# A change to a kernel

A Trainium2 kernel in raw Bass. Each change is traced through the code before it is run; then its result is given, and at the end why.

## The inputs

From the reference program:

~~~python
kernel_name = 'mk_flamingo_gated_d1_seqx_r8_79acd5'
~~~

The reference program's inputs, by name, type and shape:

~~~text
x: float32 [2, 512, 128]
ctx_1024: float32 [2, 154, 128]
g_xattn: float32 [1]
g_ffn: float32 [1]
L0_xattn_Wq: float32 [128, 128]
L0_xattn_Wk: float32 [128, 128]
L0_xattn_Wv: float32 [128, 128]
L0_xattn_Wo: float32 [128, 128]
L0_ffn_Wr: float32 [128, 8]
L0_ffn_W1: float32 [8, 128, 512]
L0_ffn_b1: float32 [8, 512]
L0_ffn_W2: float32 [8, 512, 128]
L0_ffn_b2: float32 [8, 128]
~~~

## The kernel

This version passes the check below. Parts that the changes do not touch are left out, as marked.

~~~python
from contextlib import ExitStack
import concourse.bass as bass
from concourse import mybir
F32 = mybir.dt.float32
F32R = mybir.dt.float32r
BF16 = mybir.dt.bfloat16
F16 = mybir.dt.float16
U32 = mybir.dt.uint32
ALU = mybir.AluOpType
ACT = mybir.ActivationFunctionType
AX = mybir.AxisListType
P = 128
B, S, D = 2, 512, 128
C = 154
H, HD = 16, 8
T = B * S
NT = T // P
QT = S // P
C1 = C - P
CP = P + 32
Q1 = S - P
E, F = 8, 512
FC = F // P
TOPK = 2
CAP = max(1, int(T * 1.25 / E))
SLOTS = TOPK * CAP
ST = -(-SLOTS // P)
LAST = SLOTS - (ST - 1) * P
ROW = 132
SCALE = float(HD) ** -0.5
NEG = -1e30
EPS = 1e-5
FAR = 8192.0
OW = HD + 1
NG = 4 * B
VW = 32
SPLIT_FIRST = 4
PRODUCTS = ((0, 0), (0, 1), (1, 0))
PARTS = 3
def groups_of_heads(qt):
    if qt == 0:
        return [(4 * n, 4, P) for n in range(4)]
    return [(0, 3, C), (3, 3, C), (6, 3, C), (9, 3, C), (12, 2, C), (14, 2, C)]
def build(nc, x, ctxT, gx, gf, wqT, wkT, wvT, woT, wr, w1, b1T, w2, b2T, out):
    with ExitStack() as stack:
        def sb(name, shape, dt=F32):
            return stack.enter_context(nc.sbuf_tensor(name, shape, dt))
        def psum(name, shape, dt=F32):
            return stack.enter_context(nc.psum_tensor(name, shape, dt))
        def sem(name):
            return stack.enter_context(nc.semaphore(name))
        slots = nc.dram_tensor("slots", (E * SLOTS, ROW), F32, kind="Internal").ap()
        results = nc.dram_tensor("results", (TOPK * T, D), F32, kind="Internal").ap()
        X = sb("X", [P, NT, D])
        CT = sb("CT", [P, B, P + 4 * 32])
        WQ, WK, WV, WO = (sb(n, [P, D]) for n in ("WQ", "WK", "WV", "WO"))
        WR = sb("WR", [P, E])
# ... lines 58 to 61 left out
        G = sb("G", [P, 2])
# ... lines 63 to 69 left out
        minus_one = sb("minus_one", [P, 1])
        pack_q = sb("pack_q", [P, 2, 4, 4, 4, HD], F32R)
        mask_q = sb("mask_q", [P, 4, P], BF16)
        mask_k0 = sb("mask_k0", [P, P], BF16)
# ... lines 74 to 99 left out
        k1 = shared[:, B * H * C:B * H * C + B * 4 * P].rearrange("p (b i j k) -> p b i j k", b=B, i=4, j=4)
        vs = sb("vs", [P, 2 * B, H, PARTS, HD], BF16)
        v0 = sb("v0", [P, B, H, VW], BF16)
        v1 = sb("v1", [P, B, 4, 4, VW], BF16)
        top = sb("top", [P, B, QT, H])
        top2 = sb("top2", [P, QT, H, 4 * HD], BF16)
        p0_all = sb("p0_all", [P, 2 * 4 * S])
        p0 = p0_all[:, :].rearrange("p (t j q) -> p t j q", t=2, j=4)
# ... lines 108 to 116 left out
        inv = sb("inv", [P, NG, QT, 4])
        attn = sb("attn", [P, QT, 4, 4, HD])
        attnT = CT[:, :, :].rearrange("p b k -> p (b k)")
        gate = sb("gate", [P, 2])
# ... lines 121 to 140 left out
        w1_part = w1_all[:, :].rearrange("p (e w f) -> p e w f", e=E, w=2)
        w2_low = sb("w2_low", [P, SPLIT_FIRST, 2, FC, D], F32R)
        w2_high = q_pack_all[:, 0:(E - SPLIT_FIRST) * 2 * FC * D].rearrange(
            "p (e w c d) -> p e w c d", e=E - SPLIT_FIRST, w=2, c=FC)
        def w1_whole(e):
            return W1[:, e % 2] if e < SPLIT_FIRST else w_late[:, e - SPLIT_FIRST, 0]
        def w2_whole(e):
            return W2[:, e % 2] if e < SPLIT_FIRST else w_late[:, e - SPLIT_FIRST, 1].rearrange(
                "p (c d) -> p c d", c=FC)
        def w2_part(e):
            return w2_low[:, e] if e < SPLIT_FIRST else w2_high[:, e - SPLIT_FIRST]
        y = p1[:, :, :].rearrange("p t (n d) -> p t n d", d=D)
        gelu_first = sb("gelu_first", [P, 1])
        yT = sb("yT", [P, 2, ST * P])
        result_of = sb("result_of", [P, E, ST], U32)
        yk = xn_all[:, :].rearrange("p (n k d) -> p n k d", k=TOPK, n=NT)
        fin = X
        sc = psum("sc", [P, 4, 512])
        sc1 = psum("sc1", [P, 512])
        av = psum("av", [P, 512])
        turn = [psum(f"turn{n}", [P, 512]) for n in range(2)]
        x_in = [sem(f"x_in{b}") for b in range(B)]
        ctx_in, ctx_rep, wk_in, wv_in, wq_in, wo_in, small_in = (
            sem(n) for n in ("ctx_in", "ctx_rep", "wk_in", "wv_in", "wq_in", "wo_in", "small_in"))
        w_in = [sem(f"w_in{e}") for e in range(E)]
        pool_step = sem("pool_step")
        zero_ready = sem("zero_ready")
        consts1, consts2, consts3 = sem("consts1"), sem("consts2"), sem("consts3")
        laid = sem("laid")
        vec_step = sem("vec_step")
        var_ready, rstd_ready, xn_ready = sem("var_ready"), sem("rstd_ready"), sem("xn_ready")
        kv_ps, kT_ready, v_copied, v_ready = (sem(n) for n in ("kv_ps", "kT_ready", "v_copied", "v_ready"))
        minus_ready, k_packed_ps, k_packed = sem("minus_ready"), sem("k_packed_ps"), sem("k_packed")
        q_packed_ps, q_packed = sem("q_packed_ps"), sem("q_packed")
        kT_split, kTr_first, kTr_ready, k_ready = sem("kT_split"), sem("kTr_first"), sem("kTr_ready"), sem("k_ready")
        xnT_ps, xnT_ready, q_ps, q_high, q_ready = (
            sem(n) for n in ("xnT_ps", "xnT_ready", "q_ps", "q_high", "q_ready"))
        turn_full, turn_free = sem("turn_full"), sem("turn_free")
        top_ready, pack_raw_ready, pack_ready = sem("top_ready"), sem("pack_raw_ready"), sem("pack_ready")
        sc_full, sc_free, pv_done = sem("sc_full"), sem("sc_free"), sem("pv_done")
        p_low, p1_low = sem("p_low"), sem("p1_low")
        oT_ready = sem("oT_ready")
        w_high, w_split, w_late_split = sem("w_high"), sem("w_split"), sem("w_late_split")
        fold_made = sem("fold_made")
        cleared, v_part, v_left = sem("cleared"), sem("v_part"), sem("v_left")
        gate_ready = sem("gate_ready")
        rows_ready = sem("rows_ready")
        onehot_ready, slot_ready = sem("onehot_ready"), sem("slot_ready")
        diff_ready, ediff_ready = sem("diff_ready"), sem("ediff_ready")
        sent = sem("sent")
        xs_in = [sem(f"xs_in{e}") for e in range(E)]
        xsT_high = sem("xsT_high")
        xsT_ps, xsT_ready = sem("xsT_ps"), sem("xsT_ready")
        h_ps, h_ready, h_split = sem("h_ps"), sem("h_ready"), sem("h_split")
        yT_ps, yT_ready, y_ps, y_ready = sem("yT_ps"), sem("yT_ready"), sem("y_ps"), sem("y_ready")
        back = [sem(f"back{n}") for n in range(2)]
        padded, result_rows = sem("padded"), sem("result_rows")
        yk_in = [sem(f"yk_in{n}") for n in range(4)]
        weights_ready, second_ready = sem("weights_ready"), sem("second_ready")
        fin_ready, stored = sem("fin_ready"), sem("stored")
        x_d = x.rearrange("(n p) d -> p n d", p=P)
        out_d = out.rearrange("(n p) d -> p n d", p=P)
        res_d = results.rearrange("(n p k) d -> p n (k d)", p=P, k=TOPK)
        blocks = ((0, QT), (QT, QT + 2), (QT + 2, NT))
        LATER = [(1, 0), (2, 0), (1, 1), (2, 1), (1, 2), (2, 2), (1, 3), (1, 4), (2, 3), (2, 4)]
        NPIECES = 4
        BESIDE = [(6, 0, 1), (7, 0, 2), (8, 0, 3)]
        BEHIND = [(5, 0, 0), (8, 0, 4)]
        maxima_todo = [(b, qt, *h) for b in range(B) for i in range(4) for qt in range(QT)
                       for h in groups_of_heads(qt) if h[0] // 4 == i]
        shares = (7, 4, 6, 6, 6, 5, 5, 5)
        maxima_first = maxima_todo[:shares[0]]
        FIRST_HEADS = 6
        def maxima_beside(g, n):
            todo = maxima_todo[sum(shares[:g + 1]):sum(shares[:g + 2])]
            cut = (0, 1, 2, 3, None)
            return todo[cut[n]:cut[n + 1]]
        turns = shares[0] * ["maximum"] + [("pack", 0)]
        for g in range(NG + 2):
            turns += ["maximum" for n in range(3) for _ in maxima_beside(g, n)]
            turns += [("fold", g - 2)] if g >= 2 else []
            turns += ["maximum" for _ in maxima_beside(g, 3)]
            turns += ["after" for when, _, _ in BESIDE if when == g]
            turns += [("pack", g + 1)] if g + 1 < NG else []
            turns += ["after" for when, _, _ in BEHIND if when == g]
        def fold_use(g):
            return sum(t[0] != "pack" for t in turns[:turns.index(("fold", g)) + 1])
        block = stack.enter_context(nc.Block())
        @block.sync
        def _(sp):
            sp.dma_start(X[:, 0:QT, :], x_d[:, 0:QT, :]).then_inc(x_in[0], 16)
            sp.dma_start(CT[:, :, 0:C], ctxT[:, :, 0:C]).then_inc(ctx_in, 16)
            sp.dma_start(CT[:, :, C:CP], ctxT[:, :, 0:CP - C]).then_inc(ctx_in, 16)
            sp.dma_start(X[:, QT:NT, :], x_d[:, QT:NT, :]).then_inc(x_in[1], 16)
            sp.dma_start(WV[:, :], wvT).then_inc(wv_in, 16)
            sp.wait_ge(zero_ready, 1)
            sp.dma_start(slots.rearrange("(p n) r -> p n r", p=P),
                         slot0[:, :].unsqueeze(1).to_broadcast([P, E * SLOTS // P, ROW])).then_inc(laid, 16)
            sp.dma_start(results.rearrange("(p n) d -> p n d", p=P),
                         zeros[:, :].unsqueeze(1).to_broadcast([P, TOPK * T // P, D])).then_inc(laid, 16)
            sp.dma_start(G[:, 0:1], gx.partition_broadcast(P)).then_inc(small_in, 16)
            sp.dma_start(G[:, 1:2], gf.partition_broadcast(P)).then_inc(small_in, 16)
            sp.dma_start(WR[:, :], wr).then_inc(small_in, 16)
            sp.dma_start(B1[:, :, :], b1T).then_inc(small_in, 16)
            sp.dma_start(WO[:, :], woT).then_inc(wo_in, 16)
            sp.dma_start(B2[:, :], b2T).then_inc(wo_in, 16)
            for e in range(E):
                if 2 <= e < SPLIT_FIRST:
                    sp.wait_ge(w_split, e - 1)
                if e == SPLIT_FIRST:
                    sp.wait_ge(p_low, 2 * NG)
                sp.dma_start(w1_whole(e), w1[e]).then_inc(w_in[e], 16)
                sp.dma_start(w2_whole(e), w2[e].rearrange("(c p) d -> p c d", p=P)).then_inc(w_in[e], 16)
            sp.wait_ge(sent, 16 * NT * TOPK)
            for e in range(E):
                full = slots[e * SLOTS:e * SLOTS + (ST - 1) * P, :].rearrange("(n p) r -> p n r", p=P)
                sp.dma_start(xs[:, e, 0:ST - 1, :], full).then_inc(xs_in[e], 16)
                sp.dma_start(xs[0:LAST, e, ST - 1, :],
                             slots[e * SLOTS + (ST - 1) * P:(e + 1) * SLOTS, :]).then_inc(xs_in[e], 16)
            for n in range(2):
                sp.wait_ge(back[n], 16 * E // 2 * ST)
            n = NT // NPIECES
            for c in range(NPIECES):
                sp.dma_start(yk[:, n * c:n * c + n].rearrange("p n k d -> p n (k d)"),
                             res_d[:, n * c:n * c + n, :]).then_inc(yk_in[c], 16)
            for c in range(NPIECES):
                sp.wait_ge(fin_ready, c + 1)
                sp.dma_start(out_d[:, n * c:n * c + n, :], fin[:, n * c:n * c + n, :]).then_inc(stored, 16)
            sp.wait_ge(stored, 16 * NPIECES)
        @block.gpsimd
        def _(pool):
            steps = [0]
            def step(ins):
                steps[0] += 1
                ins.then_inc(pool_step, 1)
                pool.wait_ge(pool_step, steps[0])
# ... lines 277 to 284 left out
            step(pool.affine_select(out=head_mask[:, :, :], in_=head_mask[:, :, :], compare_op=ALU.is_ge,
                                    fill=0.0, base=0, pattern=[[-HD, 4], [-32, 4]], channel_multiplier=1))
            pool.affine_select(out=head_mask[:, :, :], in_=head_mask[:, :, :], compare_op=ALU.is_ge,
                               fill=0.0, base=HD - 1, pattern=[[HD, 4], [32, 4]],
                               channel_multiplier=-1).then_inc(consts1, 1)
            step(pool.memset(minus_raw[:, :, :], 0.0))
            step(pool.affine_select(out=minus_raw[:, :, :], in_=minus_raw[:, :, :], compare_op=ALU.not_equal,
                                    fill=-1.0, base=-3 * HD, pattern=[[-32, 4], [-1, 2]],
                                    channel_multiplier=1))
            def packing(dst, part_of):
                for pair, part in enumerate(part_of):
                    m = dst[:, part, :, :, pair, :]
                    last = pool.affine_select(out=m, in_=m, compare_op=ALU.not_equal, fill=1.0, base=0,
                                              pattern=[[-HD, 4], [-32, 4], [-1, HD]], channel_multiplier=1)
                return last
            def root(tiles, n):
                pool.wait_ge(var_ready, n)
                nc.gpsimd.tensor_tensor(rstd[:, slice(*tiles)], mean_var[:, slice(*tiles), 1],
                                        half[:, slice(*tiles)], ALU.pow).then_inc(rstd_ready, 1)
# ... lines 304 to 316 left out
            pool.wait_ge(cleared, 2)
            step(pool.memset(v0[:, :, :, PARTS * HD:PARTS * HD + 1], 1.0))
            for j in range(4):
                step(pool.memset(v1[32 * j:32 * j + C1, :, :, j, PARTS * HD:PARTS * HD + 1], 1.0))
            step(pool.memset(block_mask[:, :], 1.0))
            step(pool.affine_select(out=block_mask[:, :], in_=block_mask[:, :], compare_op=ALU.is_ge,
# ... lines 323 to 325 left out
            def keys_for_max(b, h0):
                pool.tensor_tensor(kTr[:, b, h0:H],
                                   kT_part[:, 0, b, 0:C].unsqueeze(1).to_broadcast([P, H - h0, C]),
                                   head_mask[:, :, :].rearrange("p i j -> p (i j)")[:, h0:H].unsqueeze(2)
                                   .to_broadcast([P, H - h0, C]), ALU.mult).then_inc(kTr_ready, 1)
# ... lines 331 to 342 left out
            for b in range(B):
                pool.wait_ge(v_part, b + 1)
                pool.tensor_tensor(v_rest[:, b].rearrange("p b (h d) -> p b h d", h=H),
                                   v_rest[:, 1 - b].rearrange("p b (h d) -> p b h d", h=H),
                                   vs[:, :, :, b, :], ALU.subtract).then_inc(v_left, 1)
                pool.tensor_tensor(k1[:, b], k_pack[:, :, b, P:CP].unsqueeze(2).to_broadcast([P, 4, 4, 32]),
                                   block_mask[:, :].unsqueeze(1).unsqueeze(3).to_broadcast([P, 4, 4, 32]),
                                   ALU.mult).then_inc(k_ready, 1)
            step(pool.memset(fold[:, :, :], 0.0))
            for part in range(PARTS + 1):
                cols = fold[:, :, 0:HD] if part < PARTS else fold[:, :, HD:OW]
                step(pool.affine_select(out=cols, in_=cols, compare_op=ALU.not_equal, fill=1.0,
                                        base=-HD * part, pattern=[[-32, 4], [-1, HD if part < PARTS else 1]],
                                        channel_multiplier=1))
            pool.memset(upto[:, :], 1.0).then_inc(fold_made, 1)
# ... lines 358 to 371 left out
            def split_weights(n):
                e = n // 2
                pool.wait_ge(w_in[e], 32)
                w, part = ((w1_whole(e), w1_part[:, e]), (w2_whole(e), w2_part(e)))[n % 2]
                step(pool.tensor_copy(part[:, 0], w))
                last = pool.tensor_tensor(part[:, 1], w, part[:, 0], ALU.subtract)
                if n % 2:
                    last.then_inc(w_split, 1)
# ... lines 380 to 413 left out
        def _(act):
            act.dma_start(WK[:, :], wkT).then_inc(wk_in, 16)
            act.dma_start(WQ[:, :], wqT).then_inc(wq_in, 16)
            act.wait_ge(kv_ps, 1)
            act.activation(kT[:, :, :], sc1[:, 0:B * CP], ACT.Copy).then_inc(kT_ready, 1)
            def turned_rows(b):
                act.wait_ge(xnT_ps, b + 1)
                act.activation(xnT[:, b, :], sc[:, b, :], ACT.Copy).then_inc(xnT_ready, 1)
            def high_queries(b):
                act.wait_ge(q_ps, b + 1)
                act.activation(qT[:, 0, b, :], sc[:, 2 + b, :], ACT.Copy).then_inc(q_high, 1)
            def packing(n):
                act.wait_ge(pack_raw_ready, n + 1)
                act.activation((pack_k, pack_q)[n][:, :, :, :, :, :], pack_raw[:, n], ACT.Copy).then_inc(pack_ready, 1)
            turned_rows(0)
            packing(0)
            high_queries(0)
            act.wait_ge(minus_ready, 1)
            for i in range(4):
                act.wait_ge(k_packed_ps, i + 1)
                act.activation(k_pack[:, i], (sc1, av)[i % 2][:, 0:B * CP].rearrange("p (b k) -> p b k", b=B),
                               ACT.Identity, bias=minus_one[:, :]).then_inc(k_packed, 1)
            def split_values(part):
                if part:
                    act.wait_ge(v_left, part)
                else:
                    act.wait_ge(v_copied, 1)
                act.activation(vs[:, :, :, part, :],
                               v_rest[:, (part + 1) % 2].rearrange("p b (h d) -> p b h d", h=H),
                               ACT.Copy).then_inc(v_part, 1)
            turned_rows(1)
            packing(1)
            act.wait_ge(kv_ps, 2)
            act.activation(v_rest[:, 1].rearrange("p b d -> p (b d)"), av[:, :],
                           ACT.Copy).then_inc(v_copied, 1)
            split_values(0)
            high_queries(1)
            def pack(g):
                act.wait_ge(q_packed_ps, g + 1)
                act.activation(q_pack[:, g % 4, g // 4, :], turn[turns.index(("pack", g)) % 2][:, :],
                               ACT.Copy).then_inc(q_packed, 1)
            act.wait_ge(k_packed, 4)
            pack(0)
            split_values(1)
            act.wait_ge(small_in, 64)
            act.activation(gate[:, :], G[:, :], ACT.Tanh).then_inc(gate_ready, 1)
            def high_weights(e):
                act.wait_ge(w_in[e], 32)
                act.activation(w1_part[:, e, 0], w1_whole(e), ACT.Copy)
                act.activation(w2_part(e)[:, 0], w2_whole(e), ACT.Copy).then_inc(w_high, 1)
            def copy_values(g):
                act.wait_ge(pv_done, g + 1)
                if g >= 2:
                    act.wait_ge(turn_full, fold_use(g - 2))
                act.activation(oT[:, g % 2, :], av[:, :], ACT.Copy).then_inc(oT_ready, 1)
            for g in range(NG):
                t = g % 2
                if g >= 2:
                    act.wait_ge(p_low, 2 * g - 2)
                    act.wait_ge(p1_low, g - 1)
                    act.wait_ge(pv_done, g - 1)
                for pair in range(2):
                    heads = slice(2 * pair, 2 * pair + 2)
                    act.wait_ge(sc_full, 3 * g + pair + 1)
                    act.activation(p0[:, t, heads, :], sc[:, heads, :], ACT.Exp, scale=SCALE)
                    act.activation(p0_part[:, t, 0, heads, :], sc[:, heads, :], ACT.Exp,
                                   scale=SCALE).then_inc(sc_free, 1)
                if g + 1 < NG:
                    pack(g + 1)
                if g >= 1:
                    copy_values(g - 1)
                act.wait_ge(sc_full, 3 * g + 3)
                act.activation(p1[:, t, :], sc1[:, 0:Q1], ACT.Exp, scale=SCALE)
                act.activation(p1_part[:, t, 0, :], sc1[:, 0:Q1], ACT.Exp, scale=SCALE).then_inc(sc_free, 1)
                if g == 0:
                    split_values(2)
            copy_values(NG - 1)
            for e in range(SPLIT_FIRST, E):
                high_weights(e)
            for k, (t0, t1) in enumerate(blocks):
                act.wait_ge(diff_ready, k + 1)
                act.activation(ediff[:, t0:t1], diff[:, t0:t1], ACT.Exp).then_inc(ediff_ready, 1)
            def high_rows(e):
                act.wait_ge(xsT_ps, e + 1)
                if e >= 2:
                    act.wait_ge(h_ps, FC * (e - 1))
                act.activation(xsT[:, e % 2, 0, :], turn[e % 2][:, 0:SLOTS], ACT.Copy).then_inc(xsT_high, 1)
            def add_bias(e):
                act.wait_ge(yT_ps, e + 1)
                if e >= 2:
                    act.wait_ge(y_ps, e - 1)
                act.activation(yT[:, e % 2, 0:SLOTS], (sc1, av)[e % 2][:, 0:SLOTS], ACT.Identity,
                               bias=B2[:, e:e + 1]).then_inc(yT_ready, 1)
            act.activation(gelu_first[:, :], G[:, 0:1], ACT.Gelu)
            act.wait_ge(wo_in, 32)
            high_rows(0)
            for e in range(E):
                if e + 1 < E:
                    high_rows(e + 1)
                if e >= 2:
                    act.wait_ge(h_split, 2 * e - 2)
                else:
                    act.wait_ge(w_late_split, E - SPLIT_FIRST)
                for c in range(FC):
                    act.wait_ge(h_ps, FC * e + c + 1)
                    act.activation(hT[:, e % 2, c, :], sc[:, c, 0:SLOTS], ACT.Gelu,
                                   bias=B1[:, e, c:c + 1]).then_inc(h_ready, 1)
                if e:
                    add_bias(e - 1)
            add_bias(E - 1)
            n = NT // NPIECES
            act.wait_ge(weights_ready, 1)
            for c in range(NPIECES):
                act.wait_ge(yk_in[c], 16)
                for t in range(n * c, n * c + n):
                    last = act.activation(yk[:, t, 1, :], yk[:, t, 1, :], ACT.Copy, scale=weight[:, t, 1:2])
                last.then_inc(second_ready, 1)
        @block.tensor
        def _(pe):
            uses, full = [0], [0]
            occupied = [None, None]
            def bank(reader=None):
                n = uses[0] % 2
                uses[0] += 1
                if occupied[n]:
                    pe.wait_ge(*occupied[n])
                if reader is None:
                    full[0] += 1
                    reader = (turn_free, full[0])
                occupied[n] = reader
                return turn[n]
            pe.wait_ge(ctx_in, 32)
            pe.wait_ge(wk_in, 16)
            pe.matmul(sc1[:, 0:B * CP], WK[:, :], CT[:, :, 0:CP], start=True, stop=True).then_inc(kv_ps, 1)
            def queries(b):
                pe.wait_ge(xnT_ready, b + 1)
                pe.matmul(sc[:, 2 + b, :], WQ[:, :], xnT[:, b, :], start=True, stop=True).then_inc(q_ps, 1)
            def turn_rows(b):
                pe.wait_ge(xn_ready, b + 1)
                for t in range(QT):
                    mm = pe.transpose(sc[:, b, t * P:t * P + P], xn[:, QT * b + t, :], identf[:, :])
                mm.then_inc(xnT_ps, 1)
            pe.wait_ge(wq_in, 16)
# ... lines 557 to 584 left out
            def pack_dims(b, i, ps):
                for part in range(2):
                    pe.matmul(ps, pack_q[:, part, i].rearrange("p j s d -> p (j s d)"), qT[:, part, b, :],
                              start=(part == 0), stop=False, skip_group_check=True)
            def pack_maxima(i, ps):
                for t in range(QT):
                    mm = pe.matmul(ps[:, t * P:t * P + P],
                                   top2[:, t, 4 * i:4 * i + 4, :].rearrange("p j s -> p (j s)"), identb[:, :],
                                   start=False, stop=True, skip_group_check=True)
                return mm
            def scores(g, pair):
                b, i = divmod(g, 4)
                pe.wait_ge(q_packed, g + 1)
                if g:
                    pe.wait_ge(sc_free, 3 * g - 2 + pair)
                for j in (2 * pair, 2 * pair + 1):
                    q = slice(32 * j, 32 * j + 32)
                    pe.matmul(sc[:, j, :], k_pack[q, i, b, 0:P], q_pack[q, i, b, :], start=True, stop=False,
                              skip_group_check=True)
                    mm = pe.matmul(sc[:, j, 0:P], identb[:, :], mask_k0[:, :], start=False, stop=True,
                                   skip_group_check=True)
                mm.then_inc(sc_full, 1)
            def last_scores(g):
                b, i = divmod(g, 4)
                if g:
                    pe.wait_ge(sc_free, 3 * g)
                pe.matmul(sc1[:, 0:Q1], k1[:, b, i].rearrange("p j k -> p (j k)"), q_pack[:, i, b, P:S],
                          start=True, stop=False, skip_group_check=True)
                pe.matmul(sc1[:, 0:32], identb[:, :], mask_k1[:, :], start=False, stop=True,
                          skip_group_check=True).then_inc(sc_full, 1)
            def values(g):
# ... lines 616 to 618 left out
                for part in range(2):
# ... lines 620 to 623 left out
                    for j in range(4):
                        pe.matmul(av[32 * j:32 * j + VW, :], v0[:, b, 4 * j + i, :],
                                  p0_part[:, g % 2, part, j, :], start=(part == 0), stop=False,
                                  skip_group_check=True)
# ... lines 628 to 633 left out
            def fold_parts(g):
                pe.wait_ge(oT_ready, g + 1)
                pe.wait_ge(fold_made, 1)
                ps = bank()
                w = 4 * OW
                for t in range(QT):
                    mm = pe.matmul(ps[:, t * w:t * w + w], oT[:, g % 2, t * P:t * P + P],
                                   fold[:, :, :].rearrange("p j d -> p (j d)"), start=(t == 0), stop=True,
                                   skip_group_check=True)
                mm.then_inc(turn_full, 1)
                use_of["fold", g] = full[0]
# ... lines 645 to 686 left out
            def pack(g):
                b, i = divmod(g, 4)
                ps = bank((q_packed, g + 1))
                pack_dims(b, i, ps[:, :])
                pe.wait_ge(top_ready, g + 1)
                pack_maxima(i, ps).then_inc(q_packed_ps, 1)
            def project_values():
                pe.wait_ge(wv_in, 16)
                pe.wait_ge(ctx_rep, B)
                pe.wait_ge(k_packed, 4)
                for b in range(B):
                    pe.matmul(av[:, b * D:b * D + D], CT[:, b, 0:P], WV[:, :], start=(b == 0), stop=True,
                              skip_group_check=True)
                for b in range(B):
                    mm = pe.matmul(av[:, (B + b) * D:(B + b) * D + D], CT[:, b, P:P + 128], WV[:, :],
                                   start=False, stop=True, skip_group_check=True)
                mm.then_inc(kv_ps, 1)
# ... lines 704 to 714 left out
            pe.wait_ge(k_ready, 1)
            pe.wait_ge(consts3, 1)
            pe.wait_ge(q_ready, 2)
            for g in range(NG + 2):
                if g == 0:
                    pe.wait_ge(kTr_ready, 1)
                if g == 2:
                    pe.wait_ge(kTr_ready, 2)
                maxima(maxima_beside(g, 0))
                if g < NG:
                    scores(g, 0)
                maxima(maxima_beside(g, 1))
                if g < NG:
                    scores(g, 1)
                maxima(maxima_beside(g, 2))
                if g < NG:
                    last_scores(g)
                if g >= 2:
                    fold_parts(g - 2)
                maxima(maxima_beside(g, 3))
                for when, k, n in BESIDE:
                    if when == g:
                        post(k, n)
                if g == 1:
                    pe.wait_ge(v_ready, 5 * B)
                if 1 <= g <= NG:
                    values(g - 1)
                if g + 1 < NG:
                    pack(g + 1)
                if g == 3:
                    pe.wait_ge(k_ready, 2)
                for when, k, n in BEHIND:
                    if when == g:
                        post(k, n)
            for k, n in LATER:
                post(k, n)
            def gather(e):
                ps = turn[e % 2]
                pe.wait_ge(xs_in[e], 32)
                if e == 0:
                    pe.wait_ge(turn_free, full[0])
                if e > 1:
                    pe.wait_ge(xsT_ready, e - 1)
                for n in range(ST):
                    m = P if n < ST - 1 else LAST
                    mm = pe.transpose(ps[:, n * P:n * P + m], xs[0:m, e, n, 0:D], identf[0:m, 0:m])
                mm.then_inc(xsT_ps, 1)
            def up(e):
                if e < SPLIT_FIRST:
                    pe.wait_ge(w_split, e + 1)
                else:
                    pe.wait_ge(w_late_split, e - SPLIT_FIRST + 1)
                pe.wait_ge(xsT_ready, e + 1)
                if e == 0:
                    pe.wait_ge(sc_free, 3 * NG)
                for c in range(FC):
                    if e:
                        pe.wait_ge(h_ready, FC * (e - 1) + c + 1)
                    for wp, xp in PRODUCTS:
                        mm = pe.matmul(sc[:, c, 0:SLOTS], w1_part[:, e, wp, c * P:c * P + P],
                                       xsT[:, e % 2, xp, :], start=(wp == xp == 0), stop=(wp == 1))
                    mm.then_inc(h_ps, 1)
            def down(e):
                ps = (sc1, av)[e % 2][:, 0:SLOTS]
                if e >= 2:
                    pe.wait_ge(y_ready, e - 1)
                pe.wait_ge(h_split, 2 * e + 2)
                for c in range(FC):
                    for wp, hp in PRODUCTS:
                        mm = pe.matmul(ps, w2_part(e)[:, wp, c, :], hT_part[:, e % 2, hp, c, :],
                                       start=(c == 0 and wp == hp == 0), stop=(c == FC - 1 and wp == 1))
                mm.then_inc(yT_ps, 1)
            def turn_results(e):
                pe.wait_ge(yT_ready, e + 1)
                pe.wait_ge(padded, 1)
                for n in range(ST):
                    mm = pe.transpose((sc1, av)[e % 2][:, n * P:n * P + P], yT[:, e % 2, n * P:n * P + P],
                                      identf[:, :])
                mm.then_inc(y_ps, 1)
            gather(0)
            for e in range(E):
                if e + 1 < E:
                    gather(e + 1)
                up(e)
                if e >= 2:
                    turn_results(e - 2)
                if e:
                    down(e - 1)
            turn_results(E - 2)
            down(E - 1)
            turn_results(E - 1)
        @block.vector
        def _(dve):
            steps, uses, banks, norms = [0], [0], [0], [0]
            def step(ins):
                steps[0] += 1
                ins.then_inc(vec_step, 1)
                dve.wait_ge(vec_step, steps[0])
            def bank():
                uses[0] += 1
                dve.wait_ge(turn_full, uses[0])
                banks[0] += 1
                return turn[(banks[0] - 1) % 2]
            def pass_bank():
                banks[0] += 1
            def statistics(tiles, src):
                for t in range(*tiles):
                    last = dve.bn_stats(stats[:, t, :], src[:, t, :])
                step(last)
                for t in range(*tiles):
                    last = dve.bn_aggr(mean_var[:, t, :], stats[:, t, :])
                step(last)
                v = mean_var[:, slice(*tiles), 1]
                dve.tensor_scalar(v, v, EPS, None, ALU.add).then_inc(var_ready, 1)
            def layernorm(tiles, src, dst, ready):
                norms[0] += 1
                dve.wait_ge(rstd_ready, norms[0])
                for t in range(*tiles):
                    last = dve.tensor_scalar(dst[:, t, 0:D], src[:, t, :], mean_var[:, t, 0:1],
                                             rstd[:, t:t + 1], ALU.subtract, ALU.mult)
                last.then_inc(ready, 1)
            def maxima(todo):
                for b, qt, h0, nh, keys in todo:
                    ps = bank()
                    dve.tensor_reduce(top[:, b, qt, h0:h0 + nh],
                                      ps[:, 0:nh * keys].rearrange("p (h k) -> p h k", h=nh),
                                      AX.X, ALU.max).then_inc(turn_free, 1)
            def split_maxima(g):
                b, i = divmod(g, 4)
                dve.wait_ge(turn_free, uses[0])
                heads = slice(4 * i, 4 * i + 4)
                step(dve.tensor_copy(top2[:, :, heads, 3 * HD], top[:, b, :, heads]))
                dve.tensor_tensor(top2[:, :, heads, 3 * HD + 1], top[:, b, :, heads],
                                  top2[:, :, heads, 3 * HD], ALU.subtract).then_inc(top_ready, 1)
            def low_parts(g):
                t = g % 2
                if g >= 2:
                    dve.wait_ge(pv_done, g - 1)
                for pair in range(2):
                    dve.wait_ge(sc_free, 3 * g + pair + 1)
                    heads = slice(2 * pair, 2 * pair + 2)
                    dve.tensor_tensor(p0_part[:, t, 1, heads], p0[:, t, heads], p0_part[:, t, 0, heads],
                                      ALU.subtract).then_inc(p_low, 1)
            def normalise(g):
                ps = bank()[:, 0:QT * 4 * OW].rearrange("p (t j d) -> p t j d", t=QT, j=4)
                step(dve.reciprocal(inv[:, g], ps[:, :, :, HD]))
                dve.tensor_tensor(attn[:, :, g % 4], ps[:, :, :, 0:HD],
                                  inv[:, g].unsqueeze(3).to_broadcast([P, QT, 4, HD]),
                                  ALU.mult).then_inc(turn_free, 1)
            def copy_turned(dst, k):
                t0, t1 = blocks[k]
                ps = bank()
                dve.tensor_copy(dst[:, t0 % QT * P:t0 % QT * P + (t1 - t0) * P],
                                ps[:, 0:(t1 - t0) * P]).then_inc(turn_free, 1)
            def residual(k):
                tiles = slice(*blocks[k])
                ps = bank()
                dve.wait_ge(gate_ready, 1)
                dve.scalar_tensor_tensor(x1[:, tiles, :].rearrange("p t d -> p (t d)"),
                                         ps[:, 0:(tiles.stop - tiles.start) * D], gate[:, 0:1],
                                         X[:, tiles, :].rearrange("p t d -> p (t d)"),
                                         ALU.mult, ALU.add).then_inc(turn_free, 1)
                dve.wait_ge(turn_free, uses[0])
                statistics(blocks[k], x1)
            def choose(k):
                t0, t1 = blocks[k]
                n = t1 - t0
                cols = slice(TOPK * t0, TOPK * t1)
                ps = bank()
                dve.tensor_copy(logits[:, t0:t1, :].rearrange("p t e -> p (t e)"),
                                ps[:, 0:n * E]).then_inc(turn_free, 1)
                dve.wait_ge(turn_free, uses[0])
                for t in range(t0, t1):
                    last = dve.max(best[:, t, :], logits[:, t, :])
                step(last)
                for t in range(t0, t1):
                    last = dve.max_index(best_at[:, t, :], best[:, t, :], logits[:, t, :])
                step(last)
                step(dve.tensor_copy(chosen[:, t0:t1, :], best_at[:, t0:t1, 0:TOPK]))
                dve.wait_ge(consts3, 2)
                oh = onehot[:, t0:t1].rearrange("p t k e -> p (t k) e")
                dve.tensor_tensor(oh, expert_no[:, :].unsqueeze(1).to_broadcast([P, n * TOPK, E]),
                                  chosen[:, t0:t1, :].rearrange("p t k -> p (t k)").unsqueeze(2)
                                  .to_broadcast([P, n * TOPK, E]), ALU.is_equal).then_inc(onehot_ready, 1)
                dve.tensor_tensor(diff[:, t0:t1], best[:, t0:t1, 1], best[:, t0:t1, 0],
                                  ALU.subtract).then_inc(diff_ready, 1)
                dve.wait_ge(onehot_ready, k + 1)
                step(dve.tensor_tensor(picked[:, cols, :].rearrange("p (t k) e -> p t (k e)", k=TOPK),
                                       oh.rearrange("p (t k) e -> p t (k e)", k=TOPK),
                                       base[:, :, :].rearrange("p k e -> p (k e)").unsqueeze(1)
                                       .to_broadcast([P, n, TOPK * E]), ALU.mult))
                step(dve.tensor_reduce(first[:, cols], picked[:, cols, :], AX.X, ALU.add))
            def place(k):
                t0, t1 = blocks[k]
                cols = slice(TOPK * t0, TOPK * t1)
                ps = bank()
                dve.tensor_tensor(picked[:, cols, :],
                                  ps[:, 0:(t1 - t0) * TOPK * E].rearrange("p (c e) -> p c e", e=E),
                                  onehot[:, t0:t1].rearrange("p t k e -> p (t k) e"),
                                  ALU.mult).then_inc(turn_free, 1)
                dve.wait_ge(turn_free, uses[0])
                step(dve.tensor_reduce(rank[:, cols], picked[:, cols, :], AX.X, ALU.add))
                dve.tensor_scalar(over[:, cols], rank[:, cols], float(CAP), FAR, ALU.is_gt, ALU.mult)
                step(dve.tensor_tensor(first[:, cols], first[:, cols], rank[:, cols], ALU.add))
                dve.tensor_tensor(slot_of[:, cols], first[:, cols], over[:, cols],
                                  ALU.add).then_inc(slot_ready, 1)
            dve.memset(pack_raw[:, :, :, :, :, :, :], 0.0).then_inc(cleared, 1)
            dve.wait_ge(x_in[0], 16)
            statistics((0, QT), X)
            dve.memset(v0[:, :, :, :], 0.0)
            dve.memset(v1[:, :, :, :, :], 0.0).then_inc(cleared, 1)
            layernorm((0, QT), X, xn, xn_ready)
            dve.wait_ge(consts2, 1)
            dve.tensor_reduce(minus_one[:, :], minus_raw[:, :, :], AX.XY, ALU.add).then_inc(minus_ready, 1)
            dve.wait_ge(kT_ready, 1)
            step(dve.tensor_copy(kT_part[:, 0], kT[:, :, :]))
            dve.tensor_tensor(kT_part[:, 1], kT[:, :, :], kT_part[:, 0], ALU.subtract).then_inc(kT_split, 1)
            dve.tensor_tensor(kTr[:, 0, 0:FIRST_HEADS],
                              kT_part[:, 0, 0, 0:C].unsqueeze(1).to_broadcast([P, FIRST_HEADS, C]),
                              head_mask[:, :, :].rearrange("p i j -> p (i j)")[:, 0:FIRST_HEADS].unsqueeze(2)
                              .to_broadcast([P, FIRST_HEADS, C]), ALU.mult).then_inc(kTr_first, 1)
            dve.wait_ge(x_in[1], 16)
            statistics((QT, NT), X)
            dve.memset(top2[:, :, :, :], 0.0).then_inc(cleared, 1)
            layernorm((QT, NT), X, xn, xn_ready)
            def place_values():
                dve.wait_ge(v_part, PARTS)
                dve.wait_ge(consts3, 1)
                for b in range(B):
                    dve.tensor_copy(v0[:, b, :, 0:PARTS * HD], vs[:, b].rearrange("p h s d -> p h (s d)")).then_inc(v_ready, 1)
                for b in range(B):
                    last_keys = vs[:, B + b].rearrange("p (j i) s d -> p i j (s d)", i=4)
                    for j in range(4):
                        q = slice(32 * j, 32 * j + C1)
                        dve.tensor_copy(v1[q, b, :, j, 0:PARTS * HD], last_keys[q, :, j, :]).then_inc(v_ready, 1)
            def low_queries(b):
                dve.wait_ge(q_high, b + 1)
                dve.tensor_tensor(qT[:, 1, b, :], sc[:, 2 + b, :], qT[:, 0, b, :],
                                  ALU.subtract).then_inc(q_ready, 1)
            low_queries(0)
            dve.wait_ge(cleared, 3)
            maxima(maxima_first)
            split_maxima(0)
            pass_bank()
            low_queries(1)
            def after(k, n):
                if n == 0:
                    copy_turned(attnT, k)
                if n == 1:
                    residual(k)
                if n == 2:
                    copy_turned(rowsT, k)
                if n == 3:
                    choose(k)
                if n == 4:
                    place(k)
            for g in range(NG + 2):
                for n in range(3):
                    maxima(maxima_beside(g, n))
                    if g == n == 1:
                        place_values()
                if g >= 2:
                    normalise(g - 2)
                if g + 1 < NG:
                    maxima(maxima_beside(g, 3))
                    split_maxima(g + 1)
                for when, k, n in BESIDE:
                    if when == g:
                        after(k, n)
                if g + 1 < NG:
                    pass_bank()
                if g < NG:
                    low_parts(g)
                if g == 6:
                    layernorm(blocks[0], x1, rows, rows_ready)
                for when, k, n in BEHIND:
                    if when == g:
                        after(k, n)
            for k, n in LATER:
                after(k, n)
                if (k, n) == (2, 1):
                    layernorm(blocks[1], x1, rows, rows_ready)
                    layernorm(blocks[2], x1, rows, rows_ready)
            dve.wait_ge(ediff_ready, len(blocks))
            step(dve.tensor_scalar(weight[:, :, 1], ediff[:, :], 1.0, None, ALU.add))
            step(dve.reciprocal(diff[:, :], weight[:, :, 1]))
            step(dve.tensor_scalar(weight[:, :, 0], diff[:, :], gate[:, 1:2], None, ALU.mult))
            dve.tensor_tensor(weight[:, :, 1], weight[:, :, 0], ediff[:, :], ALU.mult).then_inc(weights_ready, 1)
            def low_rows(e):
                dve.wait_ge(xsT_high, e + 1)
                dve.tensor_tensor(xsT[:, e % 2, 1, :], turn[e % 2][:, 0:SLOTS], xsT[:, e % 2, 0, :],
                                  ALU.subtract).then_inc(xsT_ready, 1)
            def results_out(e):
                dve.wait_ge(y_ps, e + 1)
                if e >= 2:
                    dve.wait_ge(back[e % 2], 16 * ST * (e // 2))
                dve.tensor_copy(y[:, e % 2, :, :], (sc1, av)[e % 2][:, 0:ST * D]
                                .rearrange("p (n d) -> p n d", d=D)).then_inc(y_ready, 1)
            def split_hidden(e):
                t = e % 2
                if e >= 2:
                    dve.wait_ge(yT_ps, e - 1)
                for c in range(0, FC, 2):
                    dve.wait_ge(h_ready, FC * e + c + 2)
                    h = hT[:, t, c:c + 2, :]
                    step(dve.tensor_copy(hT_part[:, t, 0, c:c + 2, 0:SLOTS], h))
                    dve.tensor_tensor(hT_part[:, t, 1, c:c + 2, 0:SLOTS], h, hT_part[:, t, 0, c:c + 2, 0:SLOTS],
                                      ALU.subtract).then_inc(h_split, 1)
            dve.memset(yT[:, :, SLOTS:ST * P], 0.0).then_inc(padded, 1)
            for e in range(SPLIT_FIRST, E):
                dve.wait_ge(w_high, e - SPLIT_FIRST + 1)
                dve.tensor_tensor(w1_part[:, e, 1], w1_whole(e), w1_part[:, e, 0], ALU.subtract)
                dve.tensor_tensor(w2_part(e)[:, 1], w2_whole(e), w2_part(e)[:, 0],
                                  ALU.subtract).then_inc(w_late_split, 1)
            low_rows(0)
            for e in range(E):
                if e + 1 < E:
                    low_rows(e + 1)
                if e >= 2:
                    results_out(e - 2)
                split_hidden(e)
                if e == 0:
                    for n in range(E):
                        dve.wait_ge(xs_in[n], 32)
                    dve.tensor_tensor(result_of[:, :, 0:ST - 1], xs[:, :, 0:ST - 1, D],
                                      choice_row[:, 0:ST - 1].unsqueeze(1).to_broadcast([P, E, ST - 1]),
                                      ALU.add).then_inc(result_rows, 1)
                    dve.tensor_tensor(result_of[0:LAST, :, ST - 1], xs[0:LAST, :, ST - 1, D],
                                      choice_row[0:LAST, ST - 1:ST].to_broadcast([LAST, E]),
                                      ALU.add).then_inc(result_rows, 1)
            results_out(E - 2)
            results_out(E - 1)
            n = NT // NPIECES
            for c in range(NPIECES):
                tiles = slice(n * c, n * c + n)
                dve.wait_ge(yk_in[c], 16)
                for t in range(n * c, n * c + n):
                    last = dve.scalar_tensor_tensor(fin[:, t, :], yk[:, t, 0, :], weight[:, t, 0:1],
                                                    x1[:, t, :], ALU.mult, ALU.add)
                step(last)
# ... lines 1055 to 1057 left out
def kernel(x, ctx_1024, g_xattn, g_ffn, L0_xattn_Wq, L0_xattn_Wk, L0_xattn_Wv, L0_xattn_Wo,
# ... lines 1059 to 1061 left out
    from concourse.bass_utils import run_bass_kernel_spmd
    woT = np.transpose(np.reshape(L0_xattn_Wo, (D, 4, 4, HD)), (2, 1, 3, 0)).reshape(D, D)
    arrays = {
        "x": np.reshape(x, (T, D)),
# ... lines 1066 to 1080 left out
    for name, a in arrays.items():
        arrays[name] = a = np.ascontiguousarray(a)
        args.append(nc.dram_tensor(name, a.shape, mybir.dt.from_np(a.dtype), kind="ExternalInput").ap())
    out = nc.dram_tensor("out", (T, D), F32, kind="ExternalOutput").ap()
# ... lines 1085 to 1088 left out
~~~

## The check

Each version is built for the chip and then run in the instruction-level simulator with its race detector on. The run must end, and the outputs must be finite and agree with the reference within bounds. A version can fail by a data race, a semaphore race, a deadlock, NaN or inf, wrong values, a read of memory that it has not written, or a refusal by the build. The simulator fills memory that was never written with NaN and refuses most reads of bytes that still belong to an earlier tile.

## Change 1, to the kernel above

~~~diff
--- before.py
+++ after.py
@@ -204,8 +204,8 @@
         blocks = ((0, QT), (QT, QT + 2), (QT + 2, NT))
         LATER = [(1, 0), (2, 0), (1, 1), (2, 1), (1, 2), (2, 2), (1, 3), (1, 4), (2, 3), (2, 4)]
         NPIECES = 4
-        BESIDE = [(6, 0, 1), (7, 0, 2), (8, 0, 3)]
-        BEHIND = [(5, 0, 0), (8, 0, 4)]
+        BESIDE = [(6, 0, 1), (7, 0, 2)]
+        BEHIND = [(5, 0, 0), (7, 0, 3), (8, 0, 4)]
         maxima_todo = [(b, qt, *h) for b in range(B) for i in range(4) for qt in range(QT)
                        for h in groups_of_heads(qt) if h[0] // 4 == i]
         shares = (7, 4, 6, 6, 6, 5, 5, 5)
@@ -480,13 +480,13 @@
                                    scale=SCALE).then_inc(sc_free, 1)
                 if g + 1 < NG:
                     pack(g + 1)
-                if g >= 1:
-                    copy_values(g - 1)
                 act.wait_ge(sc_full, 3 * g + 3)
                 act.activation(p1[:, t, :], sc1[:, 0:Q1], ACT.Exp, scale=SCALE)
                 act.activation(p1_part[:, t, 0, :], sc1[:, 0:Q1], ACT.Exp, scale=SCALE).then_inc(sc_free, 1)
                 if g == 0:
                     split_values(2)
+                if g >= 1:
+                    copy_values(g - 1)
             copy_values(NG - 1)
             for e in range(SPLIT_FIRST, E):
                 high_weights(e)
@@ -778,8 +778,9 @@
                 ps = (sc1, av)[e % 2][:, 0:SLOTS]
                 if e >= 2:
                     pe.wait_ge(y_ready, e - 1)
-                pe.wait_ge(h_split, 2 * e + 2)
                 for c in range(FC):
+                    if c % 2 == 0:
+                        pe.wait_ge(h_split, 2 * e + c // 2 + 1)
                     for wp, hp in PRODUCTS:
                         mm = pe.matmul(ps, w2_part(e)[:, wp, c, :], hT_part[:, e % 2, hp, c, :],
                                        start=(c == 0 and wp == hp == 0), stop=(c == FC - 1 and wp == 1))
@@ -941,7 +942,8 @@
                 dve.wait_ge(v_part, PARTS)
                 dve.wait_ge(consts3, 1)
                 for b in range(B):
-                    dve.tensor_copy(v0[:, b, :, 0:PARTS * HD], vs[:, b].rearrange("p h s d -> p h (s d)")).then_inc(v_ready, 1)
+                    dve.tensor_copy(v0[:, b, :, 0:PARTS * HD],
+                                    vs[:, b].rearrange("p h s d -> p h (s d)")).then_inc(v_ready, 1)
                 for b in range(B):
                     last_keys = vs[:, B + b].rearrange("p (j i) s d -> p i j (s d)", i=4)
                     for j in range(4):
@@ -985,7 +987,7 @@
                     pass_bank()
                 if g < NG:
                     low_parts(g)
-                if g == 6:
+                if (g, 0, 1) in BESIDE:
                     layernorm(blocks[0], x1, rows, rows_ready)
                 for when, k, n in BEHIND:
                     if when == g:
~~~

### Trace

1. The hunks, in order.
   - `BESIDE` loses (8,0,3) and `BEHIND` gains (7,0,3). This moves `post(0,3)`/`choose(0)`, the `turn` banks, `turn_full`, `turn_free` and the `turns` list.
   - In the Scalar loop `copy_values(g - 1)` moves behind the `p1` exponentials (`av`, `oT`, `oT_ready`, `sc1`, `sc_free`).
   - `down` waits for `h_split` per pair of chunks (`hT_part`, `sc1`/`av`).
   - `place_values` has a line break only.
   - `if g == 6` becomes `(g, 0, 1) in BESIDE`.

2. Bank sequence. `turns` near the end was fold5, after(0,2), fold6, after(0,3), after(0,4), fold7. It is now fold5, after(0,2), after(0,3), fold6, after(0,4), fold7. PE runs fold_parts(5), post(0,2), values(6), post(0,3); at g=8 fold_parts(6), values(7), post(0,4); at g=9 fold_parts(7). Vector runs normalise(5), after(0,2), low_parts(7), after(0,3); then normalise(6), after(0,4); then normalise(7). The orders agree. At g=7, `g + 1 < NG` is 8 < 8, so no pack or `pass_bank` shifts parity.

3. Does `fold_use` go stale? It is derived from `turns` and is asked only for g-2 with g at most 7, hence folds 0 to 5. All lie before the moved entry, and their counts do not change.

4. Can `post(0,3)` at g=7 block PE for ever? Its input `rowsT` comes from `copy_turned(rowsT, 0)`, which Vector issues before `low_parts(7)`. `rows` was normalised at g=6. `low_parts(7)` waits `sc_free` 22 and 23, which depend on scores(7), issued earlier on PE. `choose(0)` then needs `turn_full` from post(0,3) and `consts3` 2. values(6) ahead of post(0,3) uses low parts made at g=6. Next, fold_parts(6) reuses the bank of post(0,2), already released. The body of `post` and the second `consts3` increment are left out; no printed line makes either depend on fold 6 or values(7).

5. Does `choose(0)` overwrite live data? It writes `logits`, `best`, `best_at`, `chosen`, `onehot`, `diff`, `picked`, `first`. Each same-engine dependency keeps its `step` or wait: `dve.wait_ge(turn_free, uses[0])` and `onehot_ready, k + 1`. `post(0,4)` still follows at g=8. Their allocations are left out, so no alias can be shown. The later `rowsT` write of block 1 comes after `choose(0)` waited for the router matmuls.

6. Scalar at g=0: `copy_values` is skipped and `split_values(2)` keeps its place. At g=1: pack(2) needs PE past values(0), and last_scores(1) was issued before values(0). So `sc_full` 6 arrives, `sc_free` reaches 6, then copy_values(0) waits `pv_done` 1. At g=7: `sc_full` 24, exponentials, then `pv_done` 7 and `fold_use(4)`. fold_parts(4) ran at g=6. No cycle forms.

7. Does PE need the moved copy before the scores it delays? At g=2, `scores` waits `sc_free` 4 and 5, and `last_scores` waits 6. All are raised before copy_values(0) issues. fold_parts(0) at g=2 waits `oT_ready` 1, which Scalar raises at the end of iteration 1. Scalar does not need fold_parts(0) to reach it. At g=8 fold_parts(6) waits `oT_ready` 7, raised at the end of iteration 7.

8. `av` reuse: the waits at the head of `values` are partly left out. On printed lines fold_parts(g-2) waits `oT_ready, g - 1` ahead of values(g-1), so the bank was read before it is overwritten. `oT[:, g % 2]` remains guarded by `fold_use(g - 2)`. `p0` and `p1` slots keep their `p_low`, `p1_low` and `pv_done` waits.

9. `down`, FC = 4: `split_hidden(e)` increments once for chunks 0–1 and once for 2–3. For e=0, c=0 waits 1 and c=2 waits 2. For e=3 the values are 7 and 8, for e=7 they are 15 and 16. The increment sits on the low-part subtraction, and the high copy was stepped, so both parts of the pair are written. The last value equals the former one.

10. Does the earlier start hit an unread bank? down(0) uses `sc1`, freed by `up(0)`'s `sc_free` 24. down(1) uses `av`, read before fold_parts(7) could run. For e of 2 or more, `y_ready, e - 1` shows results_out(e-2) done. The accumulation flags are unchanged, and up(e) and turn_results(e-2) precede the group rather than interrupt it. `split_hidden(e)` waits `yT_ps, e - 1`, so `hT_part` is not rewritten early.

11. The layernorm condition holds only at g=6, since (6,0,1) remains in `BESIDE`. `rows_ready` keeps its order, and the line break changes nothing.

12. Forecast: the version should pass. The riskiest new access is PE's early read of `hT_part` chunks 0–1, closed by `pe.wait_ge(h_split, 2 * e + c // 2 + 1)`. The bank reorder is closed by identical PE and Vector sequences. The residual risk lies in omitted `post` and Pool lines.

Verdict before the run: it passes the check (chance of passing: 90 in 100).

### Result

The version passed the check.

## Why change 1 passed

A near version deadlocked:

~~~text
DeadlockException: Deadlock detected!
simulate(): machine quiescent with 10 timeline(s) still parked — deadlock:
  Core 0: DVE waits for PL, PL waits for DVE.
  Core 0: DVE is stuck at I-1945 (TensorScalarPtr, kernel.py:833): rstd_ready (Sem125) is 2 and must be >= 3. PL I-302 (TensorTensor, kernel.py:302) would add 1, but PL is stuck at it; 2 more instructions would add to it.
  Core 0: PL is stuck at I-302 (TensorTensor, kernel.py:302): var_ready (Sem124) is 2 and must be >= 3. DVE I-1963 (TensorScalarPtr, kernel.py:828) would add 1, but comes 14 instructions after I-1945, where DVE is stuck; 2 more instructions would add to it.
[cut]
~~~

From that version to this one:

~~~diff
--- before.py
+++ after.py
@@ -205,6 +205,6 @@
         LATER = [(1, 0), (2, 0), (1, 1), (2, 1), (1, 2), (2, 2), (1, 3), (1, 4), (2, 3), (2, 4)]
         NPIECES = 4
-        BESIDE = [(6, 0, 0), (7, 0, 2)]
-        BEHIND = [(6, 0, 1), (7, 0, 3), (8, 0, 4)]
+        BESIDE = [(6, 0, 1), (7, 0, 2)]
+        BEHIND = [(5, 0, 0), (7, 0, 3), (8, 0, 4)]
         maxima_todo = [(b, qt, *h) for b in range(B) for i in range(4) for qt in range(QT)
                        for h in groups_of_heads(qt) if h[0] // 4 == i]
@@ -481,6 +481,4 @@
                 if g + 1 < NG:
                     pack(g + 1)
-                if g >= 1:
-                    copy_values(g - 1)
                 act.wait_ge(sc_full, 3 * g + 3)
                 act.activation(p1[:, t, :], sc1[:, 0:Q1], ACT.Exp, scale=SCALE)
@@ -488,4 +486,6 @@
                 if g == 0:
                     split_values(2)
+                if g >= 1:
+                    copy_values(g - 1)
             copy_values(NG - 1)
             for e in range(SPLIT_FIRST, E):
@@ -779,6 +779,7 @@
                 if e >= 2:
                     pe.wait_ge(y_ready, e - 1)
-                pe.wait_ge(h_split, 2 * e + 2)
                 for c in range(FC):
+                    if c % 2 == 0:
+                        pe.wait_ge(h_split, 2 * e + c // 2 + 1)
                     for wp, hp in PRODUCTS:
                         mm = pe.matmul(ps, w2_part(e)[:, wp, c, :], hT_part[:, e % 2, hp, c, :],
@@ -942,5 +943,6 @@
                 dve.wait_ge(consts3, 1)
                 for b in range(B):
-                    dve.tensor_copy(v0[:, b, :, 0:PARTS * HD], vs[:, b].rearrange("p h s d -> p h (s d)")).then_inc(v_ready, 1)
+                    dve.tensor_copy(v0[:, b, :, 0:PARTS * HD],
+                                    vs[:, b].rearrange("p h s d -> p h (s d)")).then_inc(v_ready, 1)
                 for b in range(B):
                     last_keys = vs[:, B + b].rearrange("p (j i) s d -> p i j (s d)", i=4)
@@ -986,5 +988,5 @@
                 if g < NG:
                     low_parts(g)
-                if g == 6:
+                if (g, 0, 1) in BESIDE:
                     layernorm(blocks[0], x1, rows, rows_ready)
                 for when, k, n in BEHIND:
~~~

The tightest place is the third `layernorm`. `layernorm(blocks[0], x1, rows, rows_ready)` is Vector's third call, so it waits `rstd_ready` 3. Pool gives that only after `pool.wait_ge(var_ready, n)` with 3, and the third `var_ready` comes from `statistics` inside `residual(0)`, that is, from `after(0, 1)`. The rule comes from the code: Vector must issue `residual(0)` before this `layernorm`, because its wait blocks all its later instructions.

In this version (6,0,1) stands in `BESIDE`. The `BESIDE` loop runs before `low_parts(6)` and before the `layernorm`, so the order holds. The condition `(g, 0, 1) in BESIDE` is true at g = 6 only, the same trip as `g == 6`.

The near version had (6,0,1) in `BEHIND`, whose loop follows the `layernorm` that `if g == 6` issued. The message shows this: DVE stuck with `rstd_ready` at 2 and needing 3, PL stuck with `var_ready` at 2 and needing 3, and the DVE increment 14 instructions behind the wait.

The other moves also hold: PE and Vector take the `turn` banks in one order, `sc_free` rises before `copy_values`, and each `h_split` value covers the pair of chunks read.

On a chip. No chip run of this version is shown, and a pass in the simulator leaves that open.

The trace in hindsight. The forecast was right. Steps 2, 6, 7 and 9 decided the moved parts: the bank order agrees, `sc_free` 6 precedes `copy_values(0)`, and the `h_split` values 1, 2, then 7, 8, then 15, 16 recount correctly. Step 11 fixed the `layernorm` at g = 6 but did not trace that its third `rstd_ready` needs `residual(0)` first, which is the near version's fault. Steps 4, 5 and 8 rested partly on left-out lines: `post`, the second `consts3` increment, the allocations of the `choose` buffers and the head of `values`. The pass settles those doubts for the simulator only.

To carry over. When a stage moves between lists that run before and after a fixed call, find the increment behind that call's counted wait and check that it is still issued earlier on the waiting engine.
